# Audio tower with convolution, Gram matrices, attention and an expert layer

A Trainium2 kernel in raw Bass, and a series of changes to it. Each change is traced through the code, then its result is given.

The kernel runs three blocks in sequence, and in each block the engines are ordered only by semaphores. The first block pipelines `NG = B // 4` groups of four batch elements through transpose, convolution, normalisation, projection and grams; each stage has a lag, and most buffers have two halves chosen by parity. In that block each TensorE stage has its own PSUM banks, from `XT_BANK` at 0 to `G_BANK` at 6. The second block runs attention over pairs and feeds numbered side tasks through one PSUM bank, `SIDE`: TensorE raises `side_ready` when task `count` is done, and the engine that drains the bank raises `side_free` once, which TensorE waits for before the next task. The third block normalises again, applies a GELU layer with experts and adds the result to `h_all`.

## The inputs

The reference program's inputs, by name, type and shape:

~~~text
x: float32 [64, 250, 128]
L0_tok_kernel: float32 [3, 128, 64]
L0_tok_bias: float32 [64]
L0_tok_beta: float32 [64]
L0_tok_moving_mean: float32 [64]
L0_tok_moving_var: float32 [64]
L0_attn_w_qkv: float32 [192, 64]
L0_attn_b_qkv: float32 [192]
L0_attn_w_proj: float32 [64, 64]
L0_attn_b_proj: float32 [64]
L0_attn_scale: float32 []
L0_attn_riem_scale: float32 []
L0_attn_grassman_scale: float32 []
L0_attn_bn_gamma: float32 [24]
L0_attn_bn_beta: float32 [24]
L0_attn_bn_mean: float32 [24]
L0_attn_bn_var: float32 [24]
L0_attn_conv_w: float32 [8, 24]
L0_attn_conv_b: float32 [8]
L0_ffn_W1: float32 [64, 256]
L0_ffn_b1: float32 [256]
L0_ffn_Wg: float32 [256, 8]
L0_ffn_bg: float32 [8]
L0_ffn_Wd: float32 [8, 256, 64]
L0_ffn_bd: float32 [8, 64]
~~~

## The kernel

This version passes the check below. Parts that the changes do not touch are left out, as marked.

~~~python
from contextlib import ExitStack
import numpy as np
import concourse.bass as bass
from concourse import mybir
F32 = mybir.dt.float32
F32R = mybir.dt.float32r
BF16 = mybir.dt.bfloat16
ALU = mybir.AluOpType
ACT = mybir.ActivationFunctionType
AX = mybir.AxisListType
H, D = 8, 8
C = H * D
CIN = 128
TAPS = 3
TIN = 250
N = TIN - TAPS + 1
NT = N // 2
XT = TIN // 2
PW = 2 * N
E = 8
HID = 256
FT = 3
OG = 4
UH = 2
VW = D + 1
SLOT = 32
BN_EPS, TOK_EPS, LN_EPS = 1e-5, 1e-3, 1e-5
W_P, W_1, W_END = 0, 64, 320
V_Q, V_K, V_V, V_END = 0, FT * 128, 2 * FT * 128, 2 * FT * 128 + C
B_QK, B_END = E + E * C, E + E * C + 4 * C
def audio_tower(nc, x, w65, w128, wqk, fbias, vbias, kconv, chan, wall, wbias, mixw, mixbn, cw, cbn, consts, out):
    B = x.shape[0]
    NP = B // 2
    NG = B // 4
    G16 = B // 16
    NTILE = 2 * B
    with ExitStack() as ctx:
        def sb(name, shape, dt=F32, stack=ctx):
            return stack.enter_context(nc.sbuf_tensor(name, shape, dt))
        def sem(name):
            return ctx.enter_context(nc.semaphore(name))
        zt_dram = nc.dram_tensor("zt_scratch", (NP, 2, 2, C, 2, NT), F32, kind="Internal").ap()
        gram_dram = nc.dram_tensor("gram_scratch", (2, B, C + 1, C), F32, kind="Internal").ap()
        top_dram = nc.dram_tensor("top_scratch", (2, D, B, C), F32, kind="Internal").ap()
        m_dram = nc.dram_tensor("m_scratch", (B, H, D, D), F32, kind="Internal").ap()
        ps = ctx.enter_context(nc.psum_tensor("ps", [128, 8, 512], F32))
# ... lines 47 to 64 left out
        with ExitStack() as st:
# ... lines 66 to 76 left out
            wb_b = sb("wb_b", [1, 3, B_END], BF16, stack=st)
            xt = sb("xt", [XT, 2, 8, CIN], stack=st)
            xs = sb("xs", [CIN, 2, 2, 2 * TIN], BF16, stack=st)
            ysc = sb("ysc", [NT, 2, 8, C], stack=st)
            hg = sb("hg", [NT, 2, 8, C], stack=st)
            stat = sb("stat", [NT, 2, 5, 8], stack=st)
            zc = sb("zc", [NT, 2, 8, C], stack=st)
            zsq = sb("zsq", [NT, 2, 8, C], stack=st)
            z = sb("z", [NT, 2, 8, C], stack=st)
            zh = sb("zh", [128, 2, 4 * NT], F32R, stack=st)
            zl = sb("zl", [128, 2, 4 * NT], F32R, stack=st)
            qkt = sb("qkt", [NT, 2, 8, 2 * C], stack=st)
            graw = sb("graw", [128, 2, 4, C], stack=st)
            wqk_f = sb("wqk_f", [128, 4 * C], stack=st)
            wqkh = sb("wqkh", [128, 4 * C], F32R, stack=st)
            wqkl = sb("wqkl", [128, 4 * C], F32R, stack=st)
            wf = sb("wf", [128, V_END], stack=st)
            urgent_loaded, small_loaded = sem("urgent_loaded"), sem("small_loaded")
            a_early, a_late = sem("a_early"), sem("a_late")
            a_sqrt, late_sqrt, a_ones = sem("a_sqrt"), sem("late_sqrt"), sem("a_ones")
            wb_moved = sem("wb_moved")
            x_in = [sem("x_in_even"), sem("x_in_odd")]
            xT_ready, xs_ready, y_ready = sem("xT_ready"), sem("xs_ready"), sem("y_ready")
            ysc_ready, hg_ready, h_kept = sem("ysc_ready"), sem("hg_ready"), sem("h_kept")
            sum_ready, mean_ready, zc_ready = sem("sum_ready"), sem("mean_ready"), sem("zc_ready")
# ... lines 102 to 109 left out
            XT_BANK, Y_BANK, ZT_BANK, QK_BANK, G_BANK = 0, 2, 3, 4, 6
            DEPTH = 8
            def pipeline(eng, parts):
                def slot(i, odd):
                    for lag, do in parts:
                        g = i - lag
                        if not isinstance(i, int) or 0 <= g < NG:
                            do(g, (odd + lag) % 2)
                start = min(DEPTH, NG)
                for i in range(start):
                    slot(i, i % 2)
                if NG > start:
                    with eng.Fori(0, (NG - start) // 2) as i:
                        for odd in range(2):
                            slot(2 * i + start + odd, odd)
                for i in range(NG, NG + max(lag for lag, _ in parts)):
                    slot(i, i % 2)
            EARLY, LATE = 6, 23
            with nc.Block() as block:
                @block.sync
                def _(sp):
                    def load_x(g, par):
                        if not (isinstance(g, int) and g < 2):
                            sp.wait_ge(xT_ready, 2 * g - 2)
                        src = x[bass.ds(4 * g, 4)].rearrange("b (t p) c -> p (b t) c", p=XT)
                        sp.dma_start(xt[:, par], src).then_inc(x_in[par], 16)
                    def store_z(g, par):
                        sp.wait_ge(zl_ready, g + 1)
                        for k, src in enumerate((zh, zl)):
                            sp.dma_start(zt_dram[bass.ds(2 * g, 2), k].rearrange("a t c b n -> (t c) a (b n)"),
                                         src[:, par].bitcast(F32).rearrange("p (a n) -> p a n", a=2)
                                         ).then_inc(zt_out[par], 16)
                    def store_top(g, par):
                        sp.wait_ge(qkt_ready, 2 * g + 2)
                        for k in range(2):
                            sp.dma_start(top_dram[k, :, bass.ds(4 * g, 4), :],
                                         qkt[0:D, par, 0:8:2, k * C:(k + 1) * C]).then_inc(top_out[par], 16)
                    def store_gram(g, par):
                        sp.wait_ge(graw_ready, g + 1)
                        for k in range(2):
                            sp.dma_start(gram_dram[k, bass.ds(4 * g, 4), 0:C, :].rearrange("b r c -> r b c"),
                                         graw[k * C:(k + 1) * C, par]).then_inc(gram_out[par], 16)
                    def bias_parts(g, par):
                        if isinstance(g, int) and g == 1:
                            sp.wait_ge(a_late, 5)
                            sp.wait_ge(a_ones, 3)
                            for k in range(3):
                                sp.dma_start(wb3[k:k + 1, :], wb_b[:, k, :]).then_inc(wb_moved, 16)
                    sp.dma_start(ident[:], consts[:, 0:128]).then_inc(urgent_loaded, 16)
                    sp.dma_start(chan_sb[:], chan[0:NT]).then_inc(urgent_loaded, 16)
                    sp.dma_start(kc[:], kconv).then_inc(urgent_loaded, 16)
                    pipeline(sp, ((0, load_x), (2, bias_parts), (6, store_z), (7, store_top), (8, store_gram)))
                    for done in zt_out + top_out + gram_out:
                        sp.wait_ge(done, 16 * NG)
                @block.tensor
                def _(pe):
                    pe.wait_ge(urgent_loaded, 16 * 3)
                    def turn_x(g, par):
                        pe.wait_ge(x_in[par], 8 * g + 16 - 8 * par)
                        pe.wait_ge(xs_ready, 2 * g)
                        for k in range(8):
                            mm = pe.transpose(ps[:, XT_BANK + k // 4, (k % 4) * XT:(k % 4 + 1) * XT], xt[:, par, k, :],
                                              ident[0:XT, 0:XT])
                            if k % 4 == 3:
                                mm.then_inc(xT_ready, 1)
                    def conv(g, par):
                        pe.wait_ge(a_early, 3)
                        pe.wait_ge(xs_ready, 2 * g + 2)
                        pe.wait_ge(ysc_ready, g)
                        for k in range(8):
                            for tap in range(TAPS):
                                at = (k // 2 % 2) * TIN + (k % 2) * NT + tap
                                mm = pe.matmul(ps[0:NT, Y_BANK, k * C:(k + 1) * C], xs[:, par, k // 4, at:at + NT],
                                               kq[:, tap * C:(tap + 1) * C], start=tap == 0, stop=tap == TAPS - 1)
                        mm.then_inc(y_ready, 1)
                    def turn_z(g, par):
                        pe.wait_ge(z_ready, g + 1)
                        pe.wait_ge(zl_ready, g)
                        for k in range(4):
                            mm = pe.transpose(ps[:, ZT_BANK, k * NT:(k + 1) * NT],
                                              z[:, par, 2 * k:2 * k + 2, :].rearrange("p t c -> p (t c)"), ident[0:NT, 0:NT])
                        mm.then_inc(zT_ready, 1)
                    def project(g, par):
                        if isinstance(g, int) and g == 0:
# ... lines 194 to 197 left out
                        for k in range(4):
                            dst = ps[0:NT, QK_BANK + k // 2, (k % 2) * 4 * C:(k % 2 + 1) * 4 * C]
                            at = slice(k * NT, (k + 1) * NT)
                            pe.matmul(dst, ones3[:], wb3[:, B_QK:B_END], start=True, stop=False)
                            pe.matmul(dst, zl[:, par, at], wqkh[:], start=False, stop=False)
                            pe.matmul(dst, zh[:, par, at], wqkl[:], start=False, stop=False)
                            mm = pe.matmul(dst, zh[:, par, at], wqkh[:], start=False, stop=True)
                        mm.then_inc(qk_ready, 1)
                    def grams(g, par):
                        pe.wait_ge(qkt_ready, 2 * g + 2)
                        pe.wait_ge(graw_ready, g)
                        for b in range(4):
                            for t in range(2):
                                for k in range(2):
                                    at = slice(k * C, (k + 1) * C)
                                    mm = pe.matmul(ps[at, G_BANK, b * C:(b + 1) * C], qkt[:, par, 2 * b + t, at],
                                                   qkt[:, par, 2 * b + t, at], start=t == 0, stop=t == 1)
                        mm.then_inc(gram_ready, 1)
                    pipeline(pe, ((0, turn_x), (1, conv), (4, turn_z), (5, project), (6, grams)))
                @block.scalar
                def _(act):
                    act.wait_ge(a_early, 1)
                    nc.scalar.activation(aff[:, 0, :], chan_sb[:, 3, :], ACT.Sqrt).then_inc(a_sqrt, 1)
                    for dst, src in ((wb_f[:, 0, :], wbias), (wqk_f[:], wqk), (mw[:], mixw),
                                     (mbn[:], mixbn), (cw_sb[:], cw[0:NT]), (cbn_sb[:], cbn[0:NT]), (wf[:], w128),
                                     (w[:], w65), (eye8[:], consts[:, 144:208]), (pri[:], consts[0:NT, 208:216]),
                                     (fb[:], fbias), (vb[:], vbias[0:NT]), (bmask[:], consts[:, 216:224])):
                        act.dma_start(dst, src).then_inc(small_loaded, 16)
                    def mixing(g, par):
                        if isinstance(g, int) and g == 2:
                            act.wait_ge(a_late, 9)
                            nc.scalar.activation(minv[:], mbn[:, 1, :], ACT.Sqrt).then_inc(late_sqrt, 1)
                            nc.scalar.activation(cinv[:], cbn_sb[:, 1, :], ACT.Sqrt).then_inc(late_sqrt, 1)
                    def keep_h(g, par):
                        act.wait_ge(hg_ready, g + 1)
                        nc.scalar.copy(h_all[:, bass.ds(8 * g, 8), :], hg[:, par]).then_inc(h_kept, 1)
                    def deviation(g, par):
                        act.wait_ge(var_ready, g + 1)
                        nc.scalar.activation(stat[:, par, 4, :], stat[:, par, 3, :], ACT.Sqrt).then_inc(std_ready, 1)
                    def squares(g, par):
                        act.wait_ge(zc_ready, g + 1)
                        if not (isinstance(g, int) and g < 2):
                            act.wait_ge(ssq_ready, g - 1)
                        nc.scalar.activation(zsq[:, par], zc[:, par], ACT.Square).then_inc(zsq_ready, 1)
                    def split_z(g, par):
                        act.wait_ge(zT_ready, g + 1)
                        if not (isinstance(g, int) and g < 2):
                            act.wait_ge(zt_out[par], 16 * g - 16 * par)
                        nc.scalar.copy(zh[:, par], ps[:, ZT_BANK, 0:4 * NT]).then_inc(zh_ready, 1)
                    def keep_qk(g, par):
                        act.wait_ge(qk_ready, g + 1)
                        if not (isinstance(g, int) and g < 2):
                            act.wait_ge(gram_ready, g - 1)
                            act.wait_ge(top_out[par], 16 * g - 16 * par)
                        for k in range(2):
                            nc.scalar.copy(qkt[:, par, 4 * k:4 * k + 4, :],
                                           ps[0:NT, QK_BANK + k, :].rearrange("p (t c) -> p t c", t=4)
                                           ).then_inc(qkt_ready, 1)
                    def keep_gram(g, par):
                        act.wait_ge(gram_ready, g + 1)
                        if not (isinstance(g, int) and g < 2):
                            act.wait_ge(gram_out[par], 16 * g - 16 * par)
                        nc.scalar.copy(graw[:, par], ps[:, G_BANK, 0:4 * C].rearrange("p (b c) -> p b c", b=4)
                                       ).then_inc(graw_ready, 1)
                    pipeline(act, ((3, deviation), (2, keep_h), (1, mixing), (4, split_z), (5, keep_qk), (6, keep_gram),
                                   (2, squares)))
                @block.gpsimd
                def _(pool):
                    gp = nc.gpsimd
                    gp.memset(wb3[:], 0.0).then_inc(a_ones, 1)
                    gp.memset(ones3[:], 0.0).then_inc(a_ones, 1)
                    pool.wait_ge(a_ones, 2)
                    gp.memset(ones3[0:3, :], 1.0).then_inc(a_ones, 1)
                    def col(ap):
                        return ap.unsqueeze(2).broadcast_to([NT, 8, C])
                    def center(g, par):
                        pool.wait_ge(mean_ready, g + 1)
                        gp.tensor_tensor(zc[:, par], hg[:, par], col(stat[:, par, 1, :]), ALU.add).then_inc(zc_ready, 1)
                    def scale(g, par):
                        pool.wait_ge(rstd_ready, g + 1)
                        if not (isinstance(g, int) and g < 2):
                            pool.wait_ge(zT_ready, g - 1)
                        gp.tensor_tensor(z[:, par], zc[:, par], col(stat[:, par, 4, :]), ALU.mult).then_inc(z_ready, 1)
                    def shift(g, par):
                        pool.wait_ge(ysc_ready, g + 1)
                        if not (isinstance(g, int) and g < 2):
                            pool.wait_ge(h_kept, g - 1)
                        gp.tensor_tensor(hg[:, par], ysc[:, par], aff[:, 2, :].unsqueeze(1).broadcast_to([NT, 8, C]),
                                         ALU.add).then_inc(hg_ready, 1)
# ... lines 287 to 292 left out
                        def link(ins):
                            steps[0] += 1
                            ins.then_inc(done, 1)
                            dve.wait_ge(done, steps[0])
# ... lines 297 to 309 left out
                    def bias_parts():
                        link = link_late
                        link(nv.tensor_copy(wb_b[:, 0, :], wb_f[:, 0, :]))
                        link(nv.tensor_tensor(wb_f[:, 1, :], wb_f[:, 0, :], wb_b[:, 0, :], ALU.subtract))
                        link(nv.tensor_copy(wb_b[:, 1, :], wb_f[:, 1, :]))
                        link(nv.tensor_tensor(wb_f[:, 2, :], wb_f[:, 1, :], wb_b[:, 1, :], ALU.subtract))
                        link(nv.tensor_copy(wb_b[:, 2, :], wb_f[:, 2, :]))
# ... lines 317 to 322 left out
                    def feature_parts():
                        link = link_late
                        link(nv.tensor_copy(whi[:], wf[:]))
                        link(nv.memset(wlo[C:, :].bitcast(F32), 0.0))
                        link(nv.tensor_tensor(wlo[0:C, :], wf[0:C, :], whi[0:C, :].bitcast(F32), ALU.subtract))
# ... lines 328 to 343 left out
                    def weights(g, par):
                        if isinstance(g, int) and g < 4:
                            if g == 0:
                                dve.wait_ge(small_loaded, 16 * 13)
                            (bias_parts, qk_parts, feature_parts, mixing)[g]()
# ... lines 349 to 376 left out
                    def inverse(g, par):
                        dve.wait_ge(std_ready, g + 1)
                        nv.reciprocal(stat[:, par, 4, :], stat[:, par, 4, :]).then_inc(rstd_ready, 1)
                    def split_z(g, par):
                        dve.wait_ge(zh_ready, g + 1)
                        nv.tensor_tensor(zl[:, par], ps[:, ZT_BANK, 0:4 * NT], zh[:, par].bitcast(F32),
                                         ALU.subtract).then_inc(zl_ready, 1)
                    pipeline(dve, ((3, variance), (2, mean), (3, inverse), (0, signs), (1, batch_norm), (4, split_z),
                                   (1, weights)))
        FEATURES, FINISH = 10, 4
        NS, UNITS = 16, H // UH
        TILES = UH * FT
        ALL_TILES = TILES * UNITS * NP
        T_BANK, O_BANK, SIDE = 4, 6, 7
        T_Q1, T_Q2, T_Q3, T_V, T_G1, T_G2, T_G3, T_K1, T_K2, T_K3 = range(FEATURES)
        PROLOGUE = (T_Q1, T_Q2, T_Q3, T_V, T_K1, T_K2, T_K3, T_G1, T_G2, T_G3)
        STEPS_AT = ((1, 2), (3,), (4, 5), (6,))
        def task_base(p):
            if isinstance(p, int) and p == 0:
                return FEATURES
            return 2 * FEATURES + (FEATURES + FINISH) * (p - 1)
# ... lines 398 to 404 left out
        def steps(p, s, do):
            for k in STEPS_AT[s % 4]:
                do(p, (s // 4 + 1) * TILES + k)
        def tile_of(p, k):
            n = TILES * UNITS * p + k
            shift, k = divmod(k, TILES * UNITS)
            unit, k = divmod(k, TILES)
            exists = n >= 0 and n < ALL_TILES if isinstance(n, int) else True
            return n, exists, shift, unit, k // FT, k % FT
        ON_POOL = (0, 2, 3, 5)
        def is_on_pool(k):
            return k % TILES in ON_POOL
        def lows(p, k, on_pool):
            share = len(ON_POOL) if on_pool else TILES - len(ON_POOL)
            return share * (UNITS * p + k // TILES) + sum(is_on_pool(j) == on_pool for j in range(k % TILES + 1))
# ... lines 420 to 430 left out
        with ExitStack() as st:
# ... lines 432 to 458 left out
            GP = 2 * G16
            def carver(space):
                taken = [0]
                def carve(*shape):
                    at, n = taken[0], int(np.prod(shape))
                    taken[0] += n
                    names = "abc"[:len(shape)]
                    return space[:, at:at + n].rearrange(f"p ({' '.join(names)}) -> p {' '.join(names)}",
                                                         **dict(zip(names, shape)))
                return carve
            carve = carver(fg[:].rearrange("p a f n -> p (a f n)"))
            gw = carve(GP, D, 2 * D)
            gl, av = carve(GP, D, D), carve(GP, D, D)
            ri = carve(GP, D, D)
            fac, piv, rs, sg, sn = [carve(GP, D) for _ in range(5)]
            ss = carve(G16, D)
            carve = carver(fx[:].rearrange("p a n -> p (a n)"))
            q8 = carve(GP, D, D)
            tmp = carve(GP, D, D)
            mc = carve(B, 12)
            carve = carver(fq[:, 1].rearrange("p f n -> p (f n)"))
            mm_, mt = carve(G16, D, D), carve(G16, D, D)
            b_in, top_in, b_step, b_sqrt = sem("b_in"), sem("top_in"), sem("b_step"), sem("b_sqrt")
            m_out, m_in, m_wrap = sem("m_out"), sem("m_in"), sem("m_wrap")
            PIVOTS_DONE, M_DONE = 31, 113
            filled = sem("filled")
            zs_in = [sem("zs_in_even"), sem("zs_in_odd")]
            side_ready, side_free = sem("side_ready"), sem("side_free")
            tile2_ready = {T_Q1: sem("q2_ready"), T_G1: sem("g2_ready"), T_K1: sem("k2_ready")}
            mb_ready, qs_ready, kh_ready, kl_ready = (
                sem("mb_ready"), sem("qs_ready"), sem("kh_ready"), sem("kl_ready"))
            part_ready, mixed_ready, hi_ready = sem("part_ready"), sem("mixed_ready"), sem("hi_ready")
            lo_ready = {True: sem("lo_on_pool"), False: sem("lo_on_dve")}
            l_ready, nmax_ready, nms_ready, ebias_ready = (
                sem("l_ready"), sem("nmax_ready"), sem("nms_ready"), sem("ebias_ready"))
            exp_done, t_ready, pt_ready = sem("exp_done"), sem("t_ready"), sem("pt_ready")
            o_ready, oT_ready, rden_ready = sem("o_ready"), sem("oT_ready"), sem("rden_ready")
            hsum_ready, mean2_ready, h2_kept = sem("hsum_ready"), sem("mean2_ready"), sem("h2_kept")
            hc_ready, hsq_ready, hssq_ready, var2_ready = (
                sem("hc_ready"), sem("hsq_ready"), sem("hssq_ready"), sem("var2_ready"))
            var2_kept = sem("var2_kept")
            with nc.Block() as block:
                @block.sync
                def _(sp):
# ... lines 503 to 520 left out
                    for half in range(2):
                        sp.dma_start(mc[half * C:(half + 1) * C, :, 0:D],
                                     m_dram.rearrange("b h i j -> (h i) b j")).then_inc(m_in, 16)
                    sp.wait_ge(side_ready, FEATURES)
                    load(2, 0)
                    sp.wait_ge(side_ready, 2 * FEATURES)
                    load(3, 1)
                    with sp.Fori(0, NP // 2 - 2) as i:
                        for par in range(2):
                            p = 2 * i + par + 1
                            sp.wait_ge(side_ready, 2 * FEATURES + (FEATURES + FINISH) * (p - 1) + FEATURES)
                            load(p + 3, par)
                @block.tensor
                def _(pe):
                    def feature(count, k, q, par):
                        if k == T_Q1:
                            pe.wait_ge(zs_in[par], 32 * q + 64 - 32 * par)
                        if k == T_G1:
                            pe.wait_ge(mb_ready, q + 1)
                            pe.wait_ge(qs_ready, q + 1)
                        pe.wait_ge(side_free, count)
                        if k in (T_Q1, T_Q2, T_Q3, T_K1, T_K2, T_K3):
                            at = V_Q + 128 * (k - T_Q1) if k <= T_Q3 else V_K + 128 * (k - T_K1)
# ... lines 544 to 552 left out
                        else:
                            for t in range(4):
                                for m in (whi, wlo):
                                    mm = pe.matmul(ps[0:NT, SIDE, t * C:(t + 1) * C], zs[:, par, t * NT:(t + 1) * NT],
                                                   m[:, V_V:V_V + C], start=m is whi, stop=m is wlo)
                        mm.then_inc(side_ready, 1)
                    def finish(count, k, q, par):
                        if k == 0:
                            pe.wait_ge(oT_ready, 2 * q + 2)
                        pe.wait_ge(side_free, count)
                        if k < 2:
                            for t in range(2):
                                for og in range(2):
                                    at = (2 * t + og) * 128
                                    mm = pe.transpose(ps[0:NT, SIDE, at:at + 128],
                                                      oT[:, par, og, k * N + t * NT:k * N + (t + 1) * NT], ident[:])
                        elif k == 2:
                            for b in range(2):
                                mm = pe.transpose(ps[:, SIDE, b * NT:(b + 1) * NT],
                                                  otok[:, 2 * b:2 * b + 2, :].rearrange("p t c -> p (t c)"), ident[0:NT, 0:NT])
                        else:
                            for t in range(4):
                                mm = pe.matmul(ps[0:NT, SIDE, t * C:(t + 1) * C], oc[:, t * NT:(t + 1) * NT],
                                               w[:, W_P:W_P + C], start=True, stop=True)
                        mm.then_inc(side_ready, 1)
                    def scores(s, par, o):
                        u, b, t = s // 4, s // 2 % 2, s % 2
# ... lines 580 to 585 left out
                    def turn(S, tb):
# ... lines 587 to 589 left out
                        for mt in range(2):
                            for o in range(UH):
                                at = (UH * mt + o) * NT
                                mm = pe.transpose(ps[0:NT, T_BANK + tb, at:at + NT],
                                                  prob[:, tb, o, mt * NT:(mt + 1) * NT], ident[0:NT, 0:NT])
                        mm.then_inc(t_ready, 1)
                    def values(G, S, og, b, par):
                        pe.wait_ge(pt_ready, S + 1)
# ... lines 598 to 604 left out
                        if b == 1:
                            mm.then_inc(o_ready, 1)
                    def slot(p, par, s, first, last):
                        S = NS * p + s
# ... lines 609 to 628 left out
                    def prologue():
                        pe.wait_ge(filled, 4)
                        for n, k in enumerate(PROLOGUE):
                            feature(n, k, 0, 0)
# ... lines 633 to 641 left out
                def _(act):
                    def scaled(p, k, par):
                        n, exists, shift, u, o, ft = tile_of(p, k)
                        if not exists:
                            return
                        if not (isinstance(n, int) and n < 4):
                            act.wait_ge(lo_ready[is_on_pool(k - 4)], lows(p, k - 4, is_on_pool(k - 4)))
                        head = UH * u + o
                        nc.scalar.activation(fx[:, k % 4], fq[:, (par + shift) % 2, ft, :], ACT.Copy,
                                             scale=mix[:, 0, ft, head:head + 1]).then_inc(part_ready, 1)
                    def feature(count, k, q, par):
                        if k not in (T_Q1, T_K1, T_G1):
                            return
                        act.wait_ge(side_ready, count + 1)
                        if k == T_G1:
                            nc.scalar.copy(ga[:], ps[:, SIDE, 0:PW]).then_inc(side_free, 1)
                            act.wait_ge(side_free, count + 1)
                            nc.scalar.activation(fg[:, par, 2, :], ga[:], ACT.Square).then_inc(tile2_ready[k], 1)
                        else:
                            bias = fb[:, 0:1] if k == T_Q1 else fb[:, FT:FT + 1]
                            tile2 = fq[:, par, 2, :] if k == T_Q1 else kx[:, 0, :]
                            nc.scalar.activation(qa[:], ps[:, SIDE, 0:PW], ACT.Identity, bias=bias).then_inc(side_free, 1)
                            act.wait_ge(side_free, count + 1)
                            if k == T_Q1:
                                nc.scalar.copy(qs[:], qa[:])
                            nc.scalar.activation(tile2[0:C], qa[0:C], ACT.Square)
                            nc.scalar.copy(tile2[C:], qa[C:]).then_inc(tile2_ready[k], 1)
                    def finish(count, k, q, par):
                        if k == 2:
                            act.wait_ge(side_ready, count + 1)
                            for t in range(2):
                                ins = nc.scalar.copy(oc[0:C, :].rearrange("c (b t n) -> c b t n", b=2, t=2)[:, :, t, :],
                                                     ps[t * C:(t + 1) * C, SIDE, 0:N].rearrange("c (b n) -> c b n", b=2))
                            ins.then_inc(side_free, 1)
                    def center_squares(q):
                        act.wait_ge(hc_ready, q + 1)
                        act.wait_ge(h2_kept, q + 1)
                        nc.scalar.activation(hn[:], hc[:], ACT.Square).then_inc(hsq_ready, 1)
                    def exps(S, sp_, bank):
                        act.wait_ge(ebias_ready, S + 1)
# ... lines 682 to 694 left out
                    def copy_out(G, par, og):
                        act.wait_ge(o_ready, G + 1)
                        nc.scalar.copy(oT[:, par, og, :], ps[:, O_BANK, 0:PW]).then_inc(oT_ready, 1)
                    def slot(p, par, s, first, last):
                        S = NS * p + s
                        if s == 10 and not last:
                            act.wait_ge(side_free, task_base(p) + T_G3 + 1)
                        steps(p, s, lambda p, k: scaled(p, k + 1, par))
                        if not (first and s == 0):
# ... lines 704 to 713 left out
                    def prologue():
# ... lines 715 to 718 left out
                        for n, k in enumerate(PROLOGUE):
# ... lines 720 to 722 left out
                            feature(n, k, 0, 0)
                        act.wait_ge(side_free, FEATURES)
                        for n in range(-1, 7):
                            scaled(0, n + 1, 0)
# ... lines 727 to 736 left out
                def _(pool):
# ... lines 738 to 744 left out
                    def expand(q, third):
# ... lines 746 to 753 left out
                        if third == 2:
                            ins.then_inc(mb_ready, 1)
                    def bias(S, sp_, u):
                        pool.wait_ge(nmax_ready, S + 1)
                        sh = shift_o[:, UH * u:UH * u + UH]
# ... lines 759 to 762 left out
                        gp.tensor_tensor(ebias[:, sp_], nms[:, sp_], sh, ALU.add).then_inc(ebias_ready, 1)
                    def feature(count, k, q, par):
                        if k in (T_K2, T_K3):
                            for n, ft in ((0, 2), (1, 0)) if k == T_K2 else ((2, 1),):
# ... lines 767 to 769 left out
                    def slot(p, par, s, first, last):
                        S = NS * p + s
# ... lines 772 to 786 left out
                    def keep_variance(q):
                        pool.wait_ge(var2_ready, q + 1)
                        gp.tensor_copy(var2[:, bass.ds(4 * q, 4)], stat2[:, 3, :]).then_inc(var2_kept, 1)
# ... lines 790 to 797 left out
                    def epilogue():
                        center(NP - 1)
                        keep_variance(NP - 1)
                    pairs(pool, prologue, slot, epilogue)
                @block.vector
                def _(dve):
# ... lines 804 to 812 left out
                    def high(p, k, par):
                        n, exists, shift, u, o, ft = tile_of(p, k)
                        if exists:
                            dve.wait_ge(mixed_ready, n + 1)
                            nv.tensor_copy(Fh[:, u % 2, o, ft, :], fx[:, k % 4]).then_inc(hi_ready, 1)
# ... lines 818 to 823 left out
                    def step(p, k, par):
                        mixed(p, k, par)
                        low(p, k - 2, par)
                        high(p, k - 1, par)
                    def split_k(q, par, n, ft):
                        nv.tensor_copy(fkh[:, par, ft, :], kx[:, n % 2]).then_inc(kh_ready, 1)
                    def feature(count, k, q, par):
                        found = {T_Q2: (fq[:, par, 0, :], qa, 1), T_Q3: (fq[:, par, 1, :], qa, 2),
                                 T_G2: (fg[:, par, 0, :], ga, None), T_G3: (fg[:, par, 1, :], ga, None),
                                 T_K2: (kx[:, 1, :], qa, FT + 1), T_K3: (kx[:, 0, :], qa, FT + 2)}.get(k)
                        if found:
                            dst, src, bias = found
                            dve.wait_ge(side_ready, count + 1)
                            dve.wait_ge(side_free, count)
                            if k in (T_Q2, T_G2, T_K2):
                                dve.wait_ge(tile2_ready[k - 1], q + 1)
                            if k == T_K3:
                                dve.wait_ge(kl_ready, FT * q + 1)
                            if bias is None:
                                nv.tensor_tensor(dst, ps[:, SIDE, 0:PW], src[:], ALU.mult).then_inc(side_free, 1)
                            else:
                                nv.scalar_tensor_tensor(out=dst, in0=ps[:, SIDE, 0:PW], scalar=fb[:, bias:bias + 1],
                                                        in1=src[:], op0=ALU.add, op1=ALU.mult).then_inc(side_free, 1)
                        if k == T_Q2:
                            nv.tensor_tensor(qs[C:], qa[C:], qs[C:].bitcast(F32), ALU.subtract).then_inc(qs_ready, 1)
                        if k == T_K2:
                            split_k(q, par, 0, 2)
                        if k in (T_K2, T_K3):
                            dve.wait_ge(side_free, count + 1)
                            split_k(q, par, k - T_K1, k - T_K2)
                        if k == T_V:
                            dve.wait_ge(side_ready, count + 1)
                            nv.tensor_tensor(vx[:, par, :, :, 0:D],
                                             ps[0:NT, SIDE, 0:4 * C].rearrange("p (t h d) -> p t h d", t=4, h=H),
                                             vb[:].rearrange("p (h d) -> p h d", h=H).unsqueeze(1)
                                             .broadcast_to([NT, 4, H, D]), ALU.add).then_inc(side_free, 1)
                    def finish(count, k, q, par):
                        if k < 2:
                            dve.wait_ge(side_ready, count + 1)
                            v = ps[0:NT, SIDE, :].rearrange("p (a v) -> p a v", v=SLOT)
                            nv.reciprocal(rden[:].unsqueeze(2), v[:, :, D:D + 1]).then_inc(rden_ready, 1)
                            dve.wait_ge(rden_ready, 2 * q + k + 1)
                            nv.tensor_tensor(otok[:, 2 * k:2 * k + 2, :].rearrange("p t (h d) -> p (t h) d", h=H), v[:, :, 0:D],
                                             rden[:].unsqueeze(2).broadcast_to([NT, 2 * H, D]), ALU.mult
                                             ).then_inc(side_free, 1)
                        if k == 3:
                            dve.wait_ge(side_ready, count + 1)
                            nv.tensor_tensor(hn[:], h_all[:, bass.ds(4 * q, 4), :],
                                             ps[0:NT, SIDE, 0:4 * C].rearrange("p (t c) -> p t c", c=C),
                                             ALU.add).then_inc(side_free, 1)
                            dve.wait_ge(side_free, count + 1)
                            nv.tensor_reduce(stat2[:, 0, :], hn[:], AX.X, ALU.add).then_inc(hsum_ready, 1)
                            dve.wait_ge(hsum_ready, q + 1)
                            nv.tensor_scalar(stat2[:, 1, :], stat2[:, 0, :], -1.0 / C, None, ALU.mult
                                             ).then_inc(mean2_ready, 1)
# ... lines 879 to 890 left out
                    def slot(p, par, s, first, last):
                        S = NS * p + s
# ... lines 893 to 899 left out
                        def link(ins):
                            steps[0] += 1
                            ins.then_inc(b_step, 1)
                            dve.wait_ge(b_step, steps[0])
# ... lines 904 to 930 left out
                        def add_product(first, dst, part, left, right, shape):
                            link(nv.tensor_tensor(dst if first else part, left.unsqueeze(3).broadcast_to(shape),
                                                  right.unsqueeze(2).broadcast_to(shape), ALU.mult))
                            if not first:
                                link(nv.tensor_tensor(dst, dst, part, ALU.add))
# ... lines 936 to 983 left out
                    def epilogue():
                        for k in range(FINISH):
                            finish(task_base(NP - 1) + FINISH + k, k, NP - 1, 1)
                        variance(NP - 1)
                    pairs(dve, prologue, slot, epilogue)
        NCH = 4
        CH, CG = NTILE // NCH, NP // NCH
        with ExitStack() as st:
# ... lines 992 to 1018 left out
            AHEAD = 4
# ... lines 1020 to 1029 left out
            def exists(g):
                return not isinstance(g, int) or g < NP
# ... lines 1032 to 1038 left out
            with nc.Block() as block:
                @block.vector
                def _(dve):
# ... lines 1042 to 1055 left out
                    def choose(g, k):
                        T = 4 * g + k
# ... lines 1058 to 1077 left out
                    def group(g, par):
                        for k in range(4):
                            choose(g, k)
                            if k == 1 and exists(g + 1):
                                low(g + 1, 1 - par)
                    def quarter(c):
# ... lines 1084 to 1088 left out
                        dve.wait_ge(scaled_y, c + 1)
                        nv.tensor_tensor(h_all[:, at, :], h_all[:, at, :], yc[:, at, :], ALU.add).then_inc(res_ready, 1)
                    low(0, 0)
                    quarters(dve, group, quarter)
# ... lines 1093 to 1098 left out
                        def stat(ap):
                            return ap[:, bass.ds(4 * g, 4)].unsqueeze(2).broadcast_to([NT, 4, C])
# ... lines 1101 to 1138 left out
                def _(act):
                    nc.scalar.activation(var2[:], var2[:], ACT.Sqrt).then_inc(d_std, 1)
                    def front(g, par):
# ... lines 1142 to 1150 left out
                        for c in range(2):
                            act.wait_ge(hid_ready, 2 * g + c + 1)
                            nc.scalar.activation(hid[:, par, c], ps[:, 1 + c, 0:PW], ACT.Gelu).then_inc(gelu_done, 1)
                            act.wait_ge(gelu_done, 2 * g + c + 1)
                            nc.scalar.copy(hidh[:, par, c], hid[:, par, c]).then_inc(hidh_ready, 1)
                    def quarter(c):
                        act.wait_ge(y2_free, CH * (c + 1))
                        if c:
                            act.wait_ge(gsum_ready, c)
                        nc.scalar.activation(gexp[:], lg[:, c * CH:(c + 1) * CH, :], ACT.Exp).then_inc(gexp_ready, 1)
                    quarters(act, front, quarter)
                @block.tensor
                def _(pe):
                    pe.wait_ge(d_ones, 1)
                    def turn(g, par):
                        pe.wait_ge(z2_ready, g + 1)
                        pe.wait_ge(z2t_ready, 2 * g)
                        for t in range(2):
                            mm = pe.transpose(ps[:, 0, t * NT:(t + 1) * NT],
                                              z2[:, par, 2 * t:2 * t + 2, :].rearrange("p t c -> p (t c)"), ident[0:NT, 0:NT])
                        mm.then_inc(z2T_ready, 1)
                    def first_layer(g, par, c):
                        if c == 0:
# ... lines 1174 to 1178 left out
                    def experts(g, par, k):
                        if not (isinstance(g, int) and g == 0 and k < 2):
                            pe.wait_ge(y2_free, 4 * g + k - 1)
                        for a, (lo, hi) in enumerate(((0, E + 4 * C), (E + 4 * C, E + 8 * C))):
# ... lines 1183 to 1185 left out
                            for hp, wp in ((hidl, wlh), (hidh, wll), (hidh, wlh)):
                                for c in range(2):
                                    mm = pe.matmul(dst, hp[:, par, c, k * NT:(k + 1) * NT], wp[:, c, lo:hi],
                                                   start=False, stop=hp is hidh and wp is wlh and c == 1)
                        mm.then_inc(y2_ready, 1)
                    def group(g, par):
                        for done in hidl_ready:
# ... lines 1193 to 1214 left out
def kernel(**inputs):
# ... lines 1216 to 1219 left out
    B = a["x"].shape[0]
    nc = bacc.Bacc("TRN2", target_bir_lowering=False, num_devices=1)
    args = [nc.dram_tensor(n, v.shape, mybir.dt.from_np(v.dtype), kind="ExternalInput").ap()
            for n, v in arrays.items()]
    o = nc.dram_tensor("out_dram", (B, N, C), F32, kind="ExternalOutput").ap()
# ... lines 1225 to 1227 left out
def lay_out(a):
    f = np.float32
    row = np.arange(128)
    half, h, d = row // C, row % C // D, row % D
    def with_bias(wm, bias):
        return np.concatenate([wm, bias[None]], 0)
    wqkv = with_bias(a["L0_attn_w_qkv"].T, a["L0_attn_b_qkv"])
# ... lines 1235 to 1276 left out
~~~

## The check

Each version is built for the chip and then run in the instruction-level simulator with its race detector on. The run must end, and the outputs must be finite and agree with the reference within bounds. A version can fail by a data race (a PSUM bank conflict among them), a semaphore race, a deadlock, NaN or inf, wrong values, a read of memory that it has not written, or a refusal by the build. The simulator fills memory that was never written with NaN and refuses most reads of bytes that still belong to an earlier tile.

## Change 1, to the kernel above

~~~diff
--- before.py
+++ after.py
@@ -835,8 +835,6 @@
                             dst, src, bias = found
                             dve.wait_ge(side_ready, count + 1)
                             dve.wait_ge(side_free, count)
-                            if k in (T_Q2, T_G2, T_K2):
-                                dve.wait_ge(tile2_ready[k - 1], q + 1)
                             if k == T_K3:
                                 dve.wait_ge(kl_ready, FT * q + 1)
                             if bias is None:
~~~

The change removes the Vector engine's wait on `tile2_ready` before the T_Q2, T_G2 and T_K2 tasks in `feature`, leaving the `side_ready` and `side_free` waits. Two things are to be checked: whether ScalarE's copy into `qs` has finished before the Vector subtraction on `qs[C:]`, and whether both halves of `kx[:, 0, :]` are written before `split_k` reads them at T_K2.

At T_Q1, task 0 of `PROLOGUE`, ScalarE writes `qa[:]` with `.then_inc(side_free, 1)`, which brings `side_free` to 1. It waits for that value and only then issues `nc.scalar.copy(qs[:], qa[:])`; the next increment behind that copy is on `tile2_ready[k]`. At T_Q2, count 1, the Vector engine asks for `side_ready` at 2 and `side_free` at 1. TensorE reaches `side_ready` 2 after `pe.wait_ge(side_free, count)` with count 1, so both values follow from the `qa` write alone. The Vector engine then reads `qs[C:]` in its subtraction, and nothing places that read after ScalarE's copy. This is a data race on `qs`.

T_K1 and T_K2 are tasks 4 and 5. `side_free` reaches 5 at the `qa` write, and the square and the copy that fill `kx[:, 0, :]` come after it. `split_k(q, par, 0, 2)` reads both halves, but in the prologue the Vector engine has by then waited for `b_sqrt`, which ScalarE raises with a Sqrt issued after both of them, so no second race follows there. The race on `qs` is at T_Q2, which precedes T_K2.

Verdict: it fails with a data race.

Result: the version failed with a data race.

~~~text
RaceCondition: Single-core race (core 0)
READ(qs) without proper synchronization with prior op WRITE(qs) which is Activation instruction #138, but this READ is only synchronized with Activation instructions through #137.
Prior Instruction I-4264 : ACT TensorCopy wait:S[side_free]>=1 out=[dt.float32r@qs_set:[[496, 128], [1, 496]]] in=[dt.float32@qa_set:[[496, 128], [1, 496]]] 
Current Instruction I-6084 : DVE TensorTensor out=[dt.float32r@qs_set+31744:[[496, 64], [1, 496]]] in=[dt.float32@qa_set+31744:[[496, 64], [1, 496]], dt.float32@qs_set+31744:[[496, 64], [1, 496]]] op=AluOpType.subtract  update:S[qs_ready]++1
~~~

## Change 2, to the kernel above

~~~diff
--- before.py
+++ after.py
@@ -86,7 +86,7 @@
             zh = sb("zh", [128, 2, 4 * NT], F32R, stack=st)
             zl = sb("zl", [128, 2, 4 * NT], F32R, stack=st)
             qkt = sb("qkt", [NT, 2, 8, 2 * C], stack=st)
-            graw = sb("graw", [128, 2, 4, C], stack=st)
+            graw = sb("graw", [128, 2, 4, 2 * C], stack=st)
             wqk_f = sb("wqk_f", [128, 4 * C], stack=st)
             wqkh = sb("wqkh", [128, 4 * C], F32R, stack=st)
             wqkl = sb("wqkl", [128, 4 * C], F32R, stack=st)
@@ -147,8 +147,9 @@
                     def store_gram(g, par):
                         sp.wait_ge(graw_ready, g + 1)
                         for k in range(2):
+                            half = slice(k * C, (k + 1) * C)
                             sp.dma_start(gram_dram[k, bass.ds(4 * g, 4), 0:C, :].rearrange("b r c -> r b c"),
-                                         graw[k * C:(k + 1) * C, par]).then_inc(gram_out[par], 16)
+                                         graw[half, par, :, half]).then_inc(gram_out[par], 16)
                     def bias_parts(g, par):
                         if isinstance(g, int) and g == 1:
                             sp.wait_ge(a_late, 5)
@@ -208,10 +209,8 @@
                         pe.wait_ge(graw_ready, g)
                         for b in range(4):
                             for t in range(2):
-                                for k in range(2):
-                                    at = slice(k * C, (k + 1) * C)
-                                    mm = pe.matmul(ps[at, G_BANK, b * C:(b + 1) * C], qkt[:, par, 2 * b + t, at],
-                                                   qkt[:, par, 2 * b + t, at], start=t == 0, stop=t == 1)
+                                mm = pe.matmul(ps[:, G_BANK, b * 2 * C:(b + 1) * 2 * C], qkt[:, par, 2 * b + t, :],
+                                               qkt[:, par, 2 * b + t, :], start=t == 0, stop=t == 1)
                         mm.then_inc(gram_ready, 1)
                     pipeline(pe, ((0, turn_x), (1, conv), (4, turn_z), (5, project), (6, grams)))
                 @block.scalar
@@ -257,7 +256,7 @@
                         act.wait_ge(gram_ready, g + 1)
                         if not (isinstance(g, int) and g < 2):
                             act.wait_ge(gram_out[par], 16 * g - 16 * par)
-                        nc.scalar.copy(graw[:, par], ps[:, G_BANK, 0:4 * C].rearrange("p (b c) -> p b c", b=4)
+                        nc.scalar.copy(graw[:, par], ps[:, G_BANK, :].rearrange("p (b c) -> p b c", b=4)
                                        ).then_inc(graw_ready, 1)
                     pipeline(act, ((3, deviation), (2, keep_h), (1, mixing), (4, split_z), (5, keep_qk), (6, keep_gram),
                                    (2, squares)))
@@ -835,8 +834,6 @@
                             dst, src, bias = found
                             dve.wait_ge(side_ready, count + 1)
                             dve.wait_ge(side_free, count)
-                            if k in (T_Q2, T_G2, T_K2):
-                                dve.wait_ge(tile2_ready[k - 1], q + 1)
                             if k == T_K3:
                                 dve.wait_ge(kl_ready, FT * q + 1)
                             if bias is None:
~~~

The change computes both halves' grams in one full-width matmul per step, widens `graw`, stores only its diagonal blocks, and removes the Vector wait on `tile2_ready` in `feature`. Two things are to be checked: whether `graw[half, par, :, half]` holds the same sums that `gram_dram` received before, and whether `qs` and `kx[:, 0, :]` are complete when the Vector engine reads them at T_Q2 and T_K2.

`grams` multiplies the 128 columns of `qkt[:, par, 2 * b + t, :]` by themselves into columns 128b to 128b + 127 of `G_BANK`, so four elements fill 512 columns. Each element finishes t = 0 and t = 1 before the next `start`, which by the Trainium skill's PSUM page clears written-bits and not data. Entry (r, c) sums column r times column c, so rows and columns of one `half` hold that half's own gram. `keep_gram` copies four blocks of 128, and `graw[half, par, :, half]` is [64, 4, 64], the shape of the `gram_dram` slice. The stored sums are unchanged.

At T_Q1 ScalarE raises `side_free` to 1 with its write of `qa[:]`, and copies `qa` into `qs[:]` after that. At T_Q2 the Vector engine holds `side_ready` 2 and `side_free` 1, both of which the `qa` write suffices to release. Its subtraction reads `qs[C:]` unordered with the copy: a data race. At T_K2 `side_free` alone does not cover the writes of `kx[:, 0, :]` either, but the wait on `b_sqrt` that the Vector engine has passed before it in the prologue does.

Verdict: it fails with a data race.

Result: the version failed with a data race.

~~~text
RaceCondition: Single-core race (core 0)
READ(qs) without proper synchronization with prior op WRITE(qs) which is Activation instruction #138, but this READ is only synchronized with Activation instructions through #137.
Prior Instruction I-4184 : ACT TensorCopy wait:S[side_free]>=1 out=[dt.float32r@qs_set:[[496, 128], [1, 496]]] in=[dt.float32@qa_set:[[496, 128], [1, 496]]] 
Current Instruction I-6004 : DVE TensorTensor out=[dt.float32r@qs_set+31744:[[496, 64], [1, 496]]] in=[dt.float32@qa_set+31744:[[496, 64], [1, 496]], dt.float32@qs_set+31744:[[496, 64], [1, 496]]] op=AluOpType.subtract  update:S[qs_ready]++1
~~~

## Change 3, to the kernel above

~~~diff
--- before.py
+++ after.py
@@ -86,7 +86,7 @@
             zh = sb("zh", [128, 2, 4 * NT], F32R, stack=st)
             zl = sb("zl", [128, 2, 4 * NT], F32R, stack=st)
             qkt = sb("qkt", [NT, 2, 8, 2 * C], stack=st)
-            graw = sb("graw", [128, 2, 4, C], stack=st)
+            graw = sb("graw", [128, 2, 4, 2 * C], stack=st)
             wqk_f = sb("wqk_f", [128, 4 * C], stack=st)
             wqkh = sb("wqkh", [128, 4 * C], F32R, stack=st)
             wqkl = sb("wqkl", [128, 4 * C], F32R, stack=st)
@@ -147,8 +147,9 @@
                     def store_gram(g, par):
                         sp.wait_ge(graw_ready, g + 1)
                         for k in range(2):
+                            half = slice(k * C, (k + 1) * C)
                             sp.dma_start(gram_dram[k, bass.ds(4 * g, 4), 0:C, :].rearrange("b r c -> r b c"),
-                                         graw[k * C:(k + 1) * C, par]).then_inc(gram_out[par], 16)
+                                         graw[half, par, :, half]).then_inc(gram_out[par], 16)
                     def bias_parts(g, par):
                         if isinstance(g, int) and g == 1:
                             sp.wait_ge(a_late, 5)
@@ -208,10 +209,8 @@
                         pe.wait_ge(graw_ready, g)
                         for b in range(4):
                             for t in range(2):
-                                for k in range(2):
-                                    at = slice(k * C, (k + 1) * C)
-                                    mm = pe.matmul(ps[at, G_BANK, b * C:(b + 1) * C], qkt[:, par, 2 * b + t, at],
-                                                   qkt[:, par, 2 * b + t, at], start=t == 0, stop=t == 1)
+                                mm = pe.matmul(ps[:, G_BANK, b * 2 * C:(b + 1) * 2 * C], qkt[:, par, 2 * b + t, :],
+                                               qkt[:, par, 2 * b + t, :], start=t == 0, stop=t == 1)
                         mm.then_inc(gram_ready, 1)
                     pipeline(pe, ((0, turn_x), (1, conv), (4, turn_z), (5, project), (6, grams)))
                 @block.scalar
@@ -257,7 +256,7 @@
                         act.wait_ge(gram_ready, g + 1)
                         if not (isinstance(g, int) and g < 2):
                             act.wait_ge(gram_out[par], 16 * g - 16 * par)
-                        nc.scalar.copy(graw[:, par], ps[:, G_BANK, 0:4 * C].rearrange("p (b c) -> p b c", b=4)
+                        nc.scalar.copy(graw[:, par], ps[:, G_BANK, :].rearrange("p (b c) -> p b c", b=4)
                                        ).then_inc(graw_ready, 1)
                     pipeline(act, ((3, deviation), (2, keep_h), (1, mixing), (4, split_z), (5, keep_qk), (6, keep_gram),
                                    (2, squares)))
@@ -654,18 +653,16 @@
                             return
                         act.wait_ge(side_ready, count + 1)
                         if k == T_G1:
+                            nc.scalar.activation(fg[:, par, 2, :], ps[:, SIDE, 0:PW], ACT.Square)
                             nc.scalar.copy(ga[:], ps[:, SIDE, 0:PW]).then_inc(side_free, 1)
-                            act.wait_ge(side_free, count + 1)
-                            nc.scalar.activation(fg[:, par, 2, :], ga[:], ACT.Square).then_inc(tile2_ready[k], 1)
                         else:
                             bias = fb[:, 0:1] if k == T_Q1 else fb[:, FT:FT + 1]
                             tile2 = fq[:, par, 2, :] if k == T_Q1 else kx[:, 0, :]
+                            nc.scalar.activation(tile2[C:], ps[C:, SIDE, 0:PW], ACT.Identity, bias=bias[C:])
+                            nc.scalar.activation(tile2[0:C], ps[0:C, SIDE, 0:PW], ACT.Square, bias=bias[0:C])
+                            if k == T_Q1:
+                                nc.scalar.activation(qs[:], ps[:, SIDE, 0:PW], ACT.Identity, bias=bias)
                             nc.scalar.activation(qa[:], ps[:, SIDE, 0:PW], ACT.Identity, bias=bias).then_inc(side_free, 1)
-                            act.wait_ge(side_free, count + 1)
-                            if k == T_Q1:
-                                nc.scalar.copy(qs[:], qa[:])
-                            nc.scalar.activation(tile2[0:C], qa[0:C], ACT.Square)
-                            nc.scalar.copy(tile2[C:], qa[C:]).then_inc(tile2_ready[k], 1)
                     def finish(count, k, q, par):
                         if k == 2:
                             act.wait_ge(side_ready, count + 1)
@@ -835,8 +832,6 @@
                             dst, src, bias = found
                             dve.wait_ge(side_ready, count + 1)
                             dve.wait_ge(side_free, count)
-                            if k in (T_Q2, T_G2, T_K2):
-                                dve.wait_ge(tile2_ready[k - 1], q + 1)
                             if k == T_K3:
                                 dve.wait_ge(kl_ready, FT * q + 1)
                             if bias is None:
~~~

The change computes both halves' grams in one full-width matmul per step, has ScalarE compute `tile2`, `qs` and the `fg` square straight from PSUM before incrementing `side_free`, and drops `tile2_ready` traffic. Two things are to be checked: whether `side_free` at `count + 1` covers every ScalarE write the Vector engine reads next, and whether the diagonal blocks of `graw` equal the former grams.

At T_Q1 ScalarE issues both halves of `tile2`, then `qs[:]`, then `qa[:]`, and only `qa[:]` carries `.then_inc(side_free, 1)`. T_K1 does the same without `qs`; at T_G1 the square into `fg[:, par, 2, :]` precedes the `ga[:]` copy. The Trainium skill's PSUM page calls ScalarE's queue strict FIFO and has an attached increment fire on completion, so the count stands behind every write of the task. The kernel above already leans on this order, since its `tile2_ready` increment sits on the last of three writes. ScalarE no longer reads `qa` or `ga` back in `feature`, so its own wait is not missed, and the biases are slices of the one that `qa` takes, so each tile is computed from the same sum as before. Each task adds one, hence `side_free` at 1 for T_Q2 and at 5 for T_K2 in `PROLOGUE` covers `qs` and `kx[:, 0, :]`. All reads of `SIDE` also precede the release that TensorE awaits. The wait on `tile2_ready` in `feature` is gone along with its increments, so none of these tasks waits for a missing count.

`grams` fills 4 × 128 = 512 columns, two accumulating steps per element. Block b, restricted to rows and columns of one `half`, is that half's product with itself. `keep_gram` copies all 512 columns, and `graw[half, par, :, half]` selects exactly those blocks.

Verdict: it passes the check.

Result: the version passed the check.

## Change 4, on top of change 3

~~~diff
--- before.py
+++ after.py
@@ -653,16 +653,18 @@
                             return
                         act.wait_ge(side_ready, count + 1)
                         if k == T_G1:
-                            nc.scalar.activation(fg[:, par, 2, :], ps[:, SIDE, 0:PW], ACT.Square)
                             nc.scalar.copy(ga[:], ps[:, SIDE, 0:PW]).then_inc(side_free, 1)
+                            act.wait_ge(side_free, count + 1)
+                            nc.scalar.activation(fg[:, par, 2, :], ga[:], ACT.Square).then_inc(tile2_ready[k], 1)
                         else:
                             bias = fb[:, 0:1] if k == T_Q1 else fb[:, FT:FT + 1]
                             tile2 = fq[:, par, 2, :] if k == T_Q1 else kx[:, 0, :]
-                            nc.scalar.activation(tile2[C:], ps[C:, SIDE, 0:PW], ACT.Identity, bias=bias[C:])
-                            nc.scalar.activation(tile2[0:C], ps[0:C, SIDE, 0:PW], ACT.Square, bias=bias[0:C])
+                            nc.scalar.activation(qa[:], ps[:, SIDE, 0:PW], ACT.Identity, bias=bias).then_inc(side_free, 1)
+                            act.wait_ge(side_free, count + 1)
                             if k == T_Q1:
-                                nc.scalar.activation(qs[:], ps[:, SIDE, 0:PW], ACT.Identity, bias=bias)
-                            nc.scalar.activation(qa[:], ps[:, SIDE, 0:PW], ACT.Identity, bias=bias).then_inc(side_free, 1)
+                                nc.scalar.copy(qs[:], qa[:])
+                            nc.scalar.activation(tile2[0:C], qa[0:C], ACT.Square)
+                            nc.scalar.copy(tile2[C:], qa[C:]).then_inc(tile2_ready[k], 1)
                     def finish(count, k, q, par):
                         if k == 2:
                             act.wait_ge(side_ready, count + 1)
@@ -832,6 +834,8 @@
                             dst, src, bias = found
                             dve.wait_ge(side_ready, count + 1)
                             dve.wait_ge(side_free, count)
+                            if k in (T_Q2, T_G2, T_K2):
+                                dve.wait_ge(tile2_ready[k - 1], q + 1)
                             if k == T_K3:
                                 dve.wait_ge(kl_ready, FT * q + 1)
                             if bias is None:
~~~

The change returns ScalarE's `feature` to deriving `tile2`, `qs` and the `fg` square from `qa` and `ga`, and restores the `tile2_ready` increments and waits, leaving the wide grams. Two things are to be checked: whether each `tile2_ready` increment follows all writes that its Vector wait guards, and whether `grams`, `keep_gram` and `store_gram` agree on the layout of `G_BANK` and `graw`.

At T_Q1 ScalarE writes `qa[:]`, waits for `side_free` at `count + 1`, which that write supplies, and then issues `qs[:]`, `tile2[0:C]` and `tile2[C:]`. The last carries `.then_inc(tile2_ready[k], 1)`. T_K1 ends in the same way, and T_G1 attaches its increment to the `fg[:, par, 2, :]` square. The Trainium skill's PSUM page gives ScalarE a strict FIFO queue, so each increment stands behind all the writes of its task. The Vector engine's `tile2_ready[k - 1]` maps T_Q2, T_G2 and T_K2 to T_Q1, T_G1 and T_K1, the three keys of the dictionary. One increment per pair meets the wait for `q + 1`, before the reads of `qs[C:]` and `kx[:, 0, :]`.

`grams` writes columns 128b to 128b + 127 for b from 0 to 3, which is all 512 columns on 128 partitions. `keep_gram` reads `ps[:, G_BANK, :]` as four blocks of 128 into `graw`, whose last dimension is `2 * C` = 128. `store_gram` takes rows and columns of the same `half`, a [64, 4, 64] block for each k. The three agree.

Verdict: it passes the check.

Result: the version passed the check.

## Change 5, on top of change 3

~~~diff
--- before.py
+++ after.py
@@ -209,8 +209,10 @@
                         pe.wait_ge(graw_ready, g)
                         for b in range(4):
                             for t in range(2):
-                                mm = pe.matmul(ps[:, G_BANK, b * 2 * C:(b + 1) * 2 * C], qkt[:, par, 2 * b + t, :],
-                                               qkt[:, par, 2 * b + t, :], start=t == 0, stop=t == 1)
+                                for k in range(2):
+                                    at = slice(k * C, (k + 1) * C)
+                                    mm = pe.matmul(ps[at, G_BANK, b * C:(b + 1) * C], qkt[:, par, 2 * b + t, at],
+                                                   qkt[:, par, 2 * b + t, at], start=t == 0, stop=t == 1)
                         mm.then_inc(gram_ready, 1)
                     pipeline(pe, ((0, turn_x), (1, conv), (4, turn_z), (5, project), (6, grams)))
                 @block.scalar
@@ -483,7 +485,6 @@
             filled = sem("filled")
             zs_in = [sem("zs_in_even"), sem("zs_in_odd")]
             side_ready, side_free = sem("side_ready"), sem("side_free")
-            tile2_ready = {T_Q1: sem("q2_ready"), T_G1: sem("g2_ready"), T_K1: sem("k2_ready")}
             mb_ready, qs_ready, kh_ready, kl_ready = (
                 sem("mb_ready"), sem("qs_ready"), sem("kh_ready"), sem("kl_ready"))
             part_ready, mixed_ready, hi_ready = sem("part_ready"), sem("mixed_ready"), sem("hi_ready")
~~~

The change returns `grams` to two half-width matmuls per step, writing `C` columns per batch element, and deletes the `tile2_ready` semaphores. Two things are to be checked: whether no remaining instruction in `feature` uses `tile2_ready`, and whether the columns of `G_BANK` that `grams` writes are the ones that `keep_gram` copies and `store_gram` takes from `graw`.

In `feature`, ScalarE increments only `side_free`, attached to its `qa[:]` or `ga[:]` write. The Vector engine's `feature` waits on `side_ready`, `side_free`, and `kl_ready` for T_K3. Neither names `tile2_ready`, so deleting the dictionary leaves nothing dangling there.

`grams` now writes `ps[at, G_BANK, b * C:(b + 1) * C]`. With C = 64 and b from 0 to 3 this is columns 0 to 255 of bank 6, on partitions 0 to 63 for k = 0 and 64 to 127 for k = 1. `keep_gram` still copies `ps[:, G_BANK, :]`, all 512 columns. The other printed stages of the block write banks 0 to 5, so columns 256 to 511 have no writer. At g = 0 `gram_ready` reaches 1 and ScalarE's copy reads that unwritten half of the bank.

A second fault lies behind it: block b of `graw` starts at column 128b, while element b's gram lies at 64b, so `store_gram` would send element 2's gram to element 1 for k = 0. The copy comes before the store, so the unwritten read is met first.

Verdict: it reads memory that it has not written, or goes out of bounds.

Result: the version read memory that it had not written, or went out of bounds.

~~~text
RuntimeError: Attempt to read data for psum tensor ps (id: 1) accessed memory that's partially uninitialized
~~~
